# A change to a kernel

A Trainium2 kernel in Tile for eight cores. Each change is traced through the code before it is run; then its result is given, and at the end why.

## The inputs

From the reference program:

~~~python
kernel_name = 'mk_prb_d1_jaxref_r4_4d471f'
_drawn_inputs = setup_float32
def setup_float32(seed: int=0):
    np.random.seed(seed)
    _w = jnp.asarray
    def _L0_attn_setup():
        import jax, jax.numpy as jnp
        import numpy as np
        B, T, D, N, R = (2, 512, 256, 16, 64)
        key = jax.random.key(0)
        ks = jax.random.split(key, 8)
        sc = 0.02
        return {'x': jax.random.normal(ks[0], (B, T, D), jnp.float32), 'W_in': jax.random.normal(ks[1], (2 * D, D), jnp.float32) * sc, 'conv_w': jax.random.normal(ks[2], (D, 3), jnp.float32) * sc, 'W_x': jax.random.normal(ks[3], (R + 2 * N, D), jnp.float32) * sc, 'W_dt': jax.random.normal(ks[4], (D, R), jnp.float32) * sc, 'b_dt': jnp.ones((D,), jnp.float32), 'A_log': jnp.full((D, N), -2.0, jnp.float32), 'D_param': jnp.ones((D,), jnp.float32), 'W_C': jax.random.normal(ks[5], (D, N), jnp.float32) * sc, 'W_out': jax.random.normal(ks[6], (D, D), jnp.float32) * sc}
    _L0_attn_in = _L0_attn_setup()
    def _L0_ffn_setup():
        import jax, jax.numpy as jnp
        import numpy as np
        B, C, D = (2, 512, 256)
        I = 512
        E, K = (8, 2)
        CF = 1.25
        key = jax.random.key(0)
        k1, k2, k3, k4 = jax.random.split(key, 4)
        scale = 0.02
        return {'hidden_states': jax.random.normal(k1, (B, C, D), jnp.float32), 'Wg': jax.random.normal(k2, (E, D), jnp.float32) * scale, 'W1': jax.random.normal(k3, (E, D, 2 * I), jnp.float32) * scale, 'W2': jax.random.normal(k4, (E, I, D), jnp.float32) * scale}
    _L0_ffn_in = _L0_ffn_setup()
    _d = {'L0_attn_x': _L0_attn_in['x'], 'L0_attn_W_in': _L0_attn_in['W_in'], 'L0_attn_conv_w': _L0_attn_in['conv_w'], 'L0_attn_W_x': _L0_attn_in['W_x'], 'L0_attn_W_dt': _L0_attn_in['W_dt'], 'L0_attn_b_dt': _L0_attn_in['b_dt'], 'L0_attn_A_log': _L0_attn_in['A_log'], 'L0_attn_D_param': _L0_attn_in['D_param'], 'L0_attn_W_C': _L0_attn_in['W_C'], 'L0_attn_W_out': _L0_attn_in['W_out'], 'L0_ffn_Wg': _L0_ffn_in['Wg'], 'L0_ffn_W1': _L0_ffn_in['W1'], 'L0_ffn_W2': _L0_ffn_in['W2']}
    _x0 = _d['L0_attn_x']
    _d['L0_attn_x'] = jax.random.normal(jax.random.fold_in(jax.random.key(0), 1), (1, 4096, 256), dtype=_x0.dtype)
    del _x0
    return _d
def setup_float32(seed=0):
    import zlib
    import numpy as np
    out = dict(_drawn_inputs(seed))
    spreads = {'L0_attn_b_dt': (1.0, 0.6), 'L0_attn_A_log': (-2.0, 0.6), 'L0_attn_D_param': (1.0, 0.6)}
    factors = {'L0_attn_W_in': 8.0,
     'L0_attn_conv_w': 8.0,
     'L0_attn_W_x': 8.0,
     'L0_attn_W_C': 8.0,
     'L0_attn_W_out': 8.0,
     'L0_ffn_Wg': 29.056,
     'L0_ffn_W1': 25.376,
     'L0_ffn_W2': 25.32}
    for name, (base, spread) in spreads.items():
        noise = np.random.default_rng([zlib.crc32(name.encode()), seed]).standard_normal(out[name].shape)
        drawn = base * np.exp(spread * noise) if base else spread * noise
        out[name] = jnp.asarray(drawn.astype(out[name].dtype))
    for name, factor in factors.items():
        out[name] = (out[name] * factor).astype(out[name].dtype)
    return out
def setup_inputs():
    return {k: jnp.asarray(v).astype(jnp.bfloat16) for k, v in setup_float32(0).items()}
~~~

## The kernel

This version passes the check below.

~~~python
import math
from contextlib import ExitStack
import numpy as np
import ml_dtypes
import concourse.bass as bass
import concourse.tile as tile
from concourse import mybir
from concourse.expressions import smax, smin
AF = mybir.ActivationFunctionType
ALU = mybir.AluOpType
AX = mybir.AxisListType
BF = mybir.dt.bfloat16
I32 = mybir.dt.int32
U32 = mybir.dt.uint32
F32 = mybir.dt.float32
G8 = [list(range(8))]
T, D, E, CAP = 4096, 256, 8, 1280
NK = 4
CHK = T // NK
LN_EPS = 1e-5
DT_EPS = 1e-5
NCH = 5
def input_shard_spec():
    return {}
def _tables(nc):
    bf = ml_dtypes.bfloat16
    ident = np.eye(128, dtype=np.float32)
    upper = np.triu(np.ones((128, 128), np.float32), 1)
    sel = np.zeros((128, 2, 32), np.float32)
    for p in range(128):
        for h in range(2):
            sel[p, h, h * 16 + p // 8] = 1.0
    ramp = np.tile(np.arange(128, dtype=np.float32), (128, 1))
    cst = np.concatenate([ident, upper, sel.reshape(128, 64), ramp], axis=1)
    percore = np.zeros((8, 8, 2), np.float32)
    for c in range(8):
        for p in range(8):
            side, k = divmod(p, 4)
            gone = (side == 0 and k == 0 and c == 0) or (side == 1 and k == 3 and c == 7)
            percore[c, p, 0] = 0.0 if gone else 1.0
            percore[c, p, 1] = 1.0 if p < c else 0.0
    own = np.zeros((8, 128, NK + 1), np.float32)
    for c in range(8):
        own[c, :, 0:NK] = 1 + c * NK + np.arange(NK)
        own[c, :, NK] = np.arange(128)
    return (nc.inline_tensor(cst.astype(bf), name="cst_tab"),
            nc.inline_tensor(own, name="own_tab"),
            nc.inline_tensor(percore, name="percore_tab"))
def kernel(tc, ins, outs):
    nc = tc.nc
    out = outs[0]
    x = ins["L0_attn_x"]
    cst_d, own_d, pc_d = _tables(nc)
    V, S, PE, PL = nc.vector, nc.scalar, nc.tensor, nc.gpsimd
    groups = [(0, 1), (1, 4)]
    du_d = [nc.dram_tensor(f"du_d{i}", [16, 4, b - a, 8, 128], BF) for i, (a, b) in enumerate(groups)]
    x_d = nc.dram_tensor("x_d", [8, NK, 128, D], BF)
    y_d = nc.dram_tensor("y_d", [8, NCH, 2, 128, D], BF)
    b_d = [nc.dram_tensor(f"b_d{i}", [16, b - a, 8, 128], BF) for i, (a, b) in enumerate(groups)]
    pid = nc.sync.partition_id()
    with ExitStack() as st:
        st.enter_context(tc.manual_schedule())
        cp = st.enter_context(tc.tile_pool(name="const", bufs=1))
        wk = st.enter_context(tc.tile_pool(name="work", bufs=2))
        ps = st.enter_context(tc.tile_pool(name="ps", bufs=2, space=bass.MemoryType.PSUM))
        ph = st.enter_context(tc.tile_pool(name="ph", bufs=1, space=bass.MemoryType.PSUM))
        pacc = st.enter_context(tc.tile_pool(name="pacc", bufs=1, space=bass.MemoryType.PSUM))
        def pst(shape, dt, name):
            return ps.tile(shape, dt, name=name, tag="ps")
        ab = [0]
        def pht(shape, dt, name):
            ab[0] ^= 1
            return ph.tile(shape, dt, name=name, tag=f"ph{ab[0]}")
        warm = cp.tile([128, 512], BF, name="warm")
        V.memset(warm[:], 0.0)
        S.preload_act_table_set("natural_log_exp_and_others")
        x2 = x[0]
        xt = cp.tile([128, NK, D], BF, name="xt")
        xr = x2.rearrange("(k r) d -> r k d", k=NK)
        nc.sync.dma_start(xt[:], xr[bass.ds(pid * 128, 128)])
        win = cp.tile([128, 4, D], BF, name="win")
        S.dma_start(win[:], ins["L0_attn_W_in"][:, :].rearrange("(a p) d -> p a d", p=128))
        cst = cp.tile([128, 448], BF, name="cst")
        PL.dma_start(cst[:], cst_d[:, :])
        ident = cst[:, 0:128]
        upper = cst[:, 128:256]
        sel = cst[:, 256:320].rearrange("p (h m) -> p h m", h=2)
        ramp = cst[:, 320:448]
        cw = cp.tile([128, 2, 3], BF, name="cw")
        S.dma_start(cw[:], ins["L0_attn_conv_w"][:, :].rearrange("(a p) d -> p a d", p=128))
        hal = cp.tile([8, D], BF, name="hal")
        pc = cp.tile([8, 2], F32, name="pc")
        nc.sync.dma_start(pc[:], pc_d[bass.ds(pid, 1)].rearrange("o p c -> (o p) c"))
        nc.sync.dma_start(hal[0:1], x2[bass.ds(smax(pid * 128 - 1, 0), 1)])
        nc.sync.dma_start(hal[1:4], x2[bass.ds(pid * 128 + CHK - 1, 2 * CHK + 1)][0:2 * CHK + 1:CHK])
        nc.sync.dma_start(hal[4:7], x2[bass.ds(pid * 128 + 128, 2 * CHK + 1)][0:2 * CHK + 1:CHK])
        nc.sync.dma_start(hal[7:8], x2[bass.ds(smin(pid * 128 + 128 + 3 * CHK, T - 1), 1)])
        own = cp.tile([128, NK + 1], F32, name="own")
        wx = cp.tile([96, D], BF, name="wx")
        S.dma_start(wx[:], ins["L0_attn_W_x"][:, :])
        wg = cp.tile([8, D], BF, name="wg")
        nc.sync.dma_start(wg[:], ins["L0_ffn_Wg"][:, :])
        wdt = cp.tile([128, 2, 64], BF, name="wdt")
        PL.dma_start(wdt[:], ins["L0_attn_W_dt"][:, :].rearrange("(a p) d -> p a d", p=128))
        bdt = cp.tile([1, D], BF, name="bdt")
        PL.dma_start(bdt[:], ins["L0_attn_b_dt"][:][None])
        wc = cp.tile([128, 2, 128], BF, name="wc")
        PL.memset(wc[:], 0.0)
        PL.dma_start(wc[:, :, 96:112], ins["L0_attn_W_C"][:, :].rearrange("(a p) d -> p a d", p=128))
        alog = cp.tile([128, 2, 2], BF, name="alog")
        for h in range(2):
            for nh in range(2):
                nc.sync.dma_start(alog[:, h, nh:nh + 1],
                                  ins["L0_attn_A_log"][bass.ds(pid * 16 + h * 128, 16), nh * 8:nh * 8 + 8][:, :, None])
        dpr = cp.tile([128, 2], BF, name="dpr")
        PL.dma_start(dpr[:], ins["L0_attn_D_param"][:].rearrange("(a p) -> p a", p=128))
        wout = cp.tile([128, 2, D], BF, name="wout")
        PL.dma_start(wout[:], ins["L0_attn_W_out"][:, :].rearrange("(a p) d -> p a d", p=128))
        nc.sync.dma_start(own[:], own_d[bass.ds(pid, 1)].rearrange("o p c -> (o p) c"))
        w1 = cp.tile([128, 2, 1024], BF, name="w1")
        w2 = cp.tile([128, 4, D], BF, name="w2")
        ones = cp.tile([128, 512], BF, name="ones")
        PL.memset(ones[:], 1.0)
        cbias = cp.tile([128, 1], F32, name="cbias")
        V.memset(cbias[:], LN_EPS)
        mv = cp.tile([128, NK + 1, 2], F32, name="mv")
        V.memset(mv[:, 0], 1.0)
        wxT = cp.tile([128, 2, 112], BF, name="wxT")
        V.memset(wxT[:], 0.0)
        cwf = cp.tile([128, 2, 3], F32, name="cwf")
        V.tensor_copy(cwf[:], cw[:])
        dg = cp.tile([128, 2, 3, 128], BF, name="dg")
        for a in range(2):
            for j in range(3):
                V.tensor_scalar(dg[:, a, j], ident, cwf[:, a, j:j + 1], None, op0=ALU.mult)
        def transposes(src_views):
            pt = pst([128, 8, 128], BF, "pt")
            for q, v in enumerate(src_views):
                PE.transpose(pt[:, q], v, ident)
            return pt
        def spin(n):
            dum = pst([128, 512], F32, "dum")
            for _ in range(n):
                PE.matmul(dum[:], warm[:, 0:128], warm[:], start=True, stop=True)
        spin(8)
        wcT = cp.tile([128, 2, 2, 3, 128], BF, name="wcT")
        pws = []
        for dk in range(2):
            pw = pht([128, 2, 512], F32, "pw")
            for a in range(2):
                PE.matmul(pw[:, a, 0:384], win[:, a, dk * 128:dk * 128 + 128], dg[:, a].rearrange("p j e -> p (j e)"), start=True, stop=True)
            pws.append(pw)
        S.copy(wcT[:, 0].rearrange("p a j e -> p a (j e)"), pws[0][:, :, 0:384])
        wdT = cp.tile([64, 2, 128], BF, name="wdT")
        wgT = cp.tile([128, 2, 8], BF, name="wgT")
        stt = cp.tile([128, NK + 1, 6], F32, name="stt")
        lnv = cp.tile([128, NK + 1], F32, name="lnv")
        rstd = cp.tile([128, NK + 1], F32, name="rstd")
        xn = cp.tile([128, NK, D], BF, name="xn")
        hn = cp.tile([8, D], BF, name="hn")
        xnT = cp.tile([128, 2, NK, 132], BF, name="xnT")
        def stats(k):
            V.bn_stats(stt[:, k + 1], xt[:, k])
            V.bn_aggr(mv[:, k + 1], stt[:, k + 1])
        def norm(k):
            V.tensor_scalar(xn[:, k], xt[:, k], mv[:, k + 1, 0:1], rstd[:, k + 1:k + 2], op0=ALU.subtract, op1=ALU.mult)
        def rs(q0, q1):
            S.activation(lnv[:, q0:q1], mv[:, q0:q1, 1], AF.Ln, bias=cbias[:])
            S.activation(rstd[:, q0:q1], lnv[:, q0:q1], AF.Exp, scale=-0.5)
        xs = cp.tile([128, 2, 512], BF, name="xs")
        xd = cp.tile([112, 512], BF, name="xd")
        du = [cp.tile([128, 4, b - a, 128], BF, name=f"du{i}") for i, (a, b) in enumerate(groups)]
        xT = cp.tile([128, NK, 2, 128], BF, name="xT")
        wzT = cp.tile([128, 2, 2, 128], BF, name="wzT")
        woT = cp.tile([128, 2, 2, 128], BF, name="woT")
        wcpT = cp.tile([128, 2, 128], BF, name="wcpT")
        sz = cp.tile([128, NK, D], BF, name="sz")
        class Coll:
            def __init__(self, stream, outs_):
                self.ctx = tc.collective(replica_groups=G8, shared_outs=outs_, sems=1, stream=stream)
                self.cc = self.ctx.__enter__()
                self.outs, self.n = outs_, 0
            def send(self, o, i, **kw):
                self.n += self.cc.remote_dma_broadcast_einops(o, i, remote_sem=self.cc.sems[0], **kw)
            def done(self):
                self.cc.wait_inc(self.cc.sems[0], self.n, acquire=self.outs)
                self.ctx.__exit__(None, None, None)
        def conv(g, part=None, pcv=None):
            k0, k1 = groups[g]
            w = (k1 - k0) * 128
            if pcv is None:
                pcv = pht([128, 2, 512], F32, "pcv")
            for a in (range(2) if part is None else (part,)):
                i = 0
                for j in range(3):
                    for dk in range(2):
                        PE.matmul(pcv[:, a, 0:w], wcT[:, dk, a, j], xnT[:, dk, k0:k1, 1 + j:129 + j], start=(i == 0), stop=(i == 5))
                        i += 1
            if part != 0:
                S.activation(xs[:, :, k0 * 128:k1 * 128], pcv[:, :, 0:w], AF.Silu)
            return pcv
        pds = {}
        def xdbl(g):
            k0, k1 = groups[g]
            cs, w = slice(k0 * 128, k1 * 128), (k1 - k0) * 128
            pxd = pst([112, 512], F32, "pxd")
            for a in range(2):
                PE.matmul(pxd[:, 0:w], wxT[:, a], xs[:, a, cs], start=(a == 0), stop=(a == 1))
            V.tensor_copy(xd[:, cs], pxd[:, 0:w])
            pd = pht([128, 2, 512], F32, "pd")
            for a in range(2):
                PE.matmul(pd[:, a, 0:w], bdt[:, a * 128:a * 128 + 128], ones[0:1, 0:w], start=True, stop=False)
                PE.matmul(pd[:, a, 0:w], wdT[:, a], xd[0:64, cs], start=False, stop=True)
            pds[g] = pd
        def dtu(g, part):
            k0, k1 = groups[g]
            cs, w = slice(k0 * 128, k1 * 128), (k1 - k0) * 128
            duf = du[g][:].rearrange("p q k t -> p q (k t)")
            if part == 0:
                pds[g] = (pds[g], wk.tile([128, 2, 384], F32, name="sp", bufs=1))
                S.activation(pds[g][1][:, :, 0:w], pds[g][0][:, :, 0:w], AF.Softplus)
                return
            sp = pds[g][1]
            V.tensor_scalar(duf[:, 0:2], sp[:, :, 0:w], DT_EPS, None, op0=ALU.add)
            V.tensor_tensor(duf[:, 2:4], duf[:, 0:2], xs[:, :, cs], op=ALU.mult)
        def fw(g, cc):
            k0, k1 = groups[g]
            cc.send(b_d[g][:], xd[64:80, k0 * 128:k1 * 128].rearrange("p (k t) -> p k t", k=k1 - k0), repeat="R n k t -> S n k R t")
            cc.send(du_d[g][:], du[g][:], rearrange="R (S a) q k t -> S a q k R t")
            cc.done()
        ld = {}
        def big(name):
            return wk.tile([128, 2, CHK], BF, name=name, bufs=3)
        def c_load(k):
            g = 0 if k < 1 else 1
            kk = k - groups[g][0]
            dtb, ub, bb = big("dtb"), big("ub"), big("bb")
            for nh in range(2):
                nc.sync.dma_start(dtb[:, nh], du_d[g][:, nh, kk].rearrange("a r t -> a (r t)")[:, None].to_broadcast([16, 8, CHK]))
                nc.sync.dma_start(bb[:, nh], b_d[g][nh * 8:nh * 8 + 8, kk].rearrange("n r t -> n (r t)")[None].to_broadcast([16, 8, CHK]))
                nc.sync.dma_start(ub[:, nh], du_d[g][:, 2 + nh, kk].rearrange("a r t -> a (r t)")[:, None].to_broadcast([16, 8, CHK]))
            ld[k] = (dtb, ub, bb)
        stats(0)
        early = pacc.tile([128, 8, 128], BF, name="early", tag="b1")
        for k in range(NK):
            for dk in range(2):
                PE.transpose(early[:, 2 * k + dk], xt[:, k, dk * 128:dk * 128 + 128], ident)
        pw_ = pst([128, 8, 128], BF, "pw_")
        for a in range(2):
            PE.transpose(pw_[:, a, 0:96], wx[:, a * 128:a * 128 + 128], ident[0:96, 0:96])
            PE.transpose(pw_[0:64, 2 + a], wdt[:, a], ident)
        late = pacc.tile([128, 8, 128], BF, name="late", tag="b0")
        for dk in range(2):
            for a in range(2):
                PE.transpose(late[:, 2 * dk + a], win[:, 2 + a, dk * 128:dk * 128 + 128], ident)
                PE.transpose(late[:, 4 + 2 * dk + a], wout[:, a, dk * 128:dk * 128 + 128], ident)
        spin(5)
        stats(1)
        stats(2)
        V.tensor_scalar(hal[:], hal[:], pc[:, 0:1], None, op0=ALU.mult)
        V.bn_stats(stt[0:8, 0], hal[:])
        V.bn_aggr(mv[0:8, 0], stt[0:8, 0])
        rs(0, 2)
        S.copy(wcT[:, 1].rearrange("p a j e -> p a (j e)"), pws[1][:, :, 0:384])
        stats(3)
        rs(2, 5)
        S.copy(wxT[:, :, 0:80], pw_[:, 0:2, 0:80])
        S.copy(wxT[:, :, 96:112], pw_[:, 0:2, 80:96])
        S.copy(wdT[:], pw_[0:64, 2:4])
        S.preload_act_table_set("silu_and_others")
        norm(0)
        V.tensor_scalar(hn[:], hal[:], mv[0:8, 0, 0:1], rstd[0:8, 0:1], op0=ALU.subtract, op1=ALU.mult)
        pxn = pht([128, 8, 128], BF, "pxn")
        for dk in range(2):
            PE.transpose(pxn[:, dk], xn[:, 0, dk * 128:dk * 128 + 128], ident)
            PE.transpose(pxn[:, 2 + dk, 0:8], hn[:, dk * 128:dk * 128 + 128], ident[0:8, 0:8])
        spin(2)
        V.tensor_copy(xnT[:, :, 0, 2:130], pxn[:, 0:2])
        V.tensor_copy(xnT[:, :, :, 1], pxn[:, 2:4, 0:4])
        V.tensor_copy(xnT[:, :, :, 130], pxn[:, 2:4, 4:8])
        cfw = Coll("fw", [du_d[0][:], b_d[0][:]])
        for k in range(1, NK):
            norm(k)
        V.tensor_copy(wzT[:].rearrange("p a b d -> p (a b) d"), late[:, 0:4])
        V.tensor_copy(woT[:].rearrange("p a b d -> p (a b) d"), late[:, 4:8])
        conv(0)
        pt = transposes([xn[:, k, dk * 128:dk * 128 + 128] for dk in range(2) for k in range(1, NK)])
        spin(2)
        S.preload_act_table_set("softplus")
        xdbl(0)
        V.tensor_copy(xnT[:, :, 1:NK, 2:130], pt[:, 0:6].rearrange("p (a k) t -> p a k t", a=2))
        V.tensor_copy(xT[:].rearrange("p k a t -> p (k a) t"), early[:])
        dtu(0, 0)
        S.preload_act_table_set("silu_and_others")
        dtu(0, 1)
        fw(0, cfw)
        c_load(0)
        pw_ = pst([128, 4, 128], BF, "pw_")
        for a in range(2):
            PE.transpose(pw_[:, a, 0:8], wg[:, a * 128:a * 128 + 128], ident[0:8, 0:8])
            PE.transpose(pw_[:, 2 + a], wc[:, a], ident)
        V.tensor_copy(wgT[:], pw_[:, 0:2, 0:8])
        V.tensor_copy(wcpT[:], pw_[:, 2:4])
        pcv = conv(1, 0)
        lps = pst([128, NK + 1, 8], F32, "lps")
        for k in range(NK):
            for dk in range(2):
                PE.matmul(lps[:, k], xT[:, k, dk], wgT[:, dk], start=(dk == 0), stop=(dk == 1))
        for dk in range(2):
            PE.matmul(lps[:, NK], ones[:, 0:128], wgT[:, dk], start=(dk == 0), stop=(dk == 1))
        conv(1, 1, pcv)
        sw = cp.tile([128, 8], F32, name="sw")
        lg = cp.tile([128, NK, 8], F32, name="lg")
        tmp = cp.tile([128, NK, 8], F32, name="tmp")
        sh = [128, NK, 8]
        V.tensor_copy(sw[:], lps[:, NK])
        V.tensor_tensor(tmp[:], sw[:, None, :].to_broadcast(sh), mv[:, 1:NK + 1, 0:1].to_broadcast(sh), op=ALU.mult)
        V.tensor_tensor(lg[:], lps[:, 0:NK], tmp[:], op=ALU.subtract)
        V.tensor_tensor(lg[:], lg[:], rstd[:, 1:NK + 1, None].to_broadcast(sh), op=ALU.mult)
        top = cp.tile([128, NK, 8], F32, name="top")
        for k in range(NK):
            V.max(top[:, k], lg[:, k])
        wh = cp.tile([128, NK, 8], U32, name="wh")
        for k in range(NK):
            V.max_index(wh[:, k], top[:, k], lg[:, k])
        e2 = cp.tile([128, NK, 2], F32, name="e2")
        V.tensor_copy(e2[:], wh[:, :, 0:2])
        sh4 = [128, NK, 2, 8]
        oh = cp.tile(sh4, F32, name="oh")
        V.tensor_tensor(oh[:], ramp[:, None, None, 0:8].to_broadcast(sh4), e2[:, :, :, None].to_broadcast(sh4), op=ALU.is_equal)
        mask = cp.tile([128, NK, 8], BF, name="mask")
        V.tensor_tensor(mask[:], oh[:, :, 0], oh[:, :, 1], op=ALU.add)
        cps = pst([1, 32], F32, "cps")
        PE.matmul(cps[:], ones[:, 0:1], mask[:].rearrange("p k e -> p (k e)"), start=True, stop=True)
        g2 = cp.tile([128, NK, 2], F32, name="g2")
        V.tensor_tensor(g2[:, :, 1], top[:, :, 1], top[:, :, 0], op=ALU.subtract)
        V.tensor_scalar(g2[:, :, 0], g2[:, :, 1], -1.0, None, op0=ALU.mult)
        S.activation(g2[:], g2[:], AF.Tanh, scale=0.5)
        cnt = cp.tile([1, 32], BF, name="cnt")
        V.tensor_copy(cnt[:], cps[:])
        cnts = cp.tile([8, NK, 8], BF, name="cnts")
        cc = Coll("cnt", [cnts[:]])
        cc.send(cnts[:].rearrange("r k e -> r (k e)"), cnt[:], repeat="R p f -> S (R p) f")
        cc.done()
        cx = Coll("xall", [x_d[:]])
        cx.send(x_d[:], xn[:], repeat="R p k d -> S R k p d")
        cx.done()
        PL.dma_start(w1[:], ins["L0_ffn_W1"][bass.ds(nc.gpsimd.partition_id(), 1)].rearrange("o (k p) f -> p (o k) f", p=128))
        PL.dma_start(w2[:], ins["L0_ffn_W2"][bass.ds(nc.gpsimd.partition_id(), 1)].rearrange("o (k p) f -> p (o k) f", p=128))
        for q in range(2):
            pz = pst([128, 2, 256], F32, "pz") if q else pht([128, 2, 256], F32, "pz")
            for k in range(2):
                for dk in range(2):
                    PE.matmul(pz[:, k], xnT[:, dk, 2 * q + k, 2:130], wzT[:, dk].rearrange("p a e -> p (a e)"), start=(dk == 0), stop=(dk == 1))
            S.activation(sz[:, 2 * q:2 * q + 2], pz[:], AF.Silu)
        S.preload_act_table_set("softplus")
        cfw = Coll("fw", [du_d[1][:], b_d[1][:]])
        xdbl(1)
        dtu(1, 0)
        S.preload_act_table_set("exp_and_others")
        sc = cp.tile([128, 2, 2], F32, name="sc")
        S.activation(sc[:], alog[:], AF.Exp)
        S.mul(sc[:], sc[:], -1.0)
        dpf = cp.tile([128, 2], F32, name="dpf")
        V.tensor_copy(dpf[:], dpr[:])
        cm = cp.tile([128, 2, 512], BF, name="cm")
        dxs = cp.tile([128, 2, 512], BF, name="dxs")
        for a in range(2):
            V.tensor_scalar(dxs[:, a], xs[:, a], dpf[:, a:a + 1], None, op0=ALU.mult)
        acc = cp.tile([8, NK, 8], F32, name="acc")
        preb = cp.tile([8, NK, 8], BF, name="preb")
        acf = cp.tile([8, NK, 8], BF, name="acf")
        acl = cp.tile([8, NK, 8], BF, name="acl")
        gp = {}
        def gate_a():
            V.tensor_scalar(g2[:], g2[:], 0.5, 0.5, op0=ALU.mult, op1=ALU.add)
            V.tensor_scalar(e10[:], e2[:], float(CAP // 128), None, op0=ALU.mult)
            V.tensor_scalar(ecap[:], e2[:], float(CAP), None, op0=ALU.mult)
            V.memset(acc[:, 0], 0.0)
            for k in range(1, NK):
                V.tensor_tensor(acc[:, k], acc[:, k - 1], cnts[:, k - 1], op=ALU.add)
            V.tensor_scalar(preb[:], cnts[:], pc[:, 1:2], None, op0=ALU.mult)
            V.tensor_copy(acf[:], acc[:])
            V.tensor_tensor(acl[:], acc[:], acf[:], op=ALU.subtract)
            pps = pst([128, 32], F32, "pps")
            PE.matmul(pps[:], upper, mask[:].rearrange("p k e -> p (k e)"), start=True, stop=False)
            for i, t_ in enumerate((preb, acf, acl)):
                PE.matmul(pps[:], ones[0:8, 0:128], t_[:].rearrange("p k e -> p (k e)"), start=False, stop=(i == 2))
            gp["pps"] = pps
        s8 = [128, NK, 2]
        e10, ecap, pos, lof, col, far, keep, yix = (cp.tile(s8, F32, name=n_) for n_ in ("e10", "ecap", "pos", "lof", "col", "far", "keep", "yix"))
        posi, loi = (cp.tile(s8, I32, name=n_) for n_ in ("posi", "loi"))
        yiu = cp.tile(s8, U32, name="yiu")
        lhot = cp.tile([128, NK, 2, 128], BF, name="lhot")
        rhot = cp.tile([128, NK, 2, 2, 80], BF, name="rhot")
        tab = cp.tile([128, 8, 2, 10], BF, name="tab")
        tabr = cp.tile([128, 8, 20], BF, name="tabr")
        tsum = cp.tile([128, 20], F32, name="tsum")
        xix = cp.tile([128, 10], F32, name="xix")
        xiu = cp.tile([128, 10], U32, name="xiu")
        def gate_b():
            V.tensor_tensor(oh[:], oh[:], gp["pps"][:].rearrange("p (k e) -> p k e", k=NK)[:, :, None].to_broadcast(sh4), op=ALU.mult)
            V.tensor_reduce(pos[:], oh[:], axis=AX.X, op=ALU.add)
            V.tensor_copy(posi[:], pos[:])
            V.tensor_scalar(loi[:], posi[:], 127, None, op0=ALU.bitwise_and)
            V.tensor_copy(lof[:], loi[:])
            V.tensor_tensor(col[:], pos[:], lof[:], op=ALU.subtract)
            V.scalar_tensor_tensor(col[:], col[:], 1.0 / 128, e10[:], op0=ALU.mult, op1=ALU.add)
            V.tensor_scalar(far[:], pos[:], float(CAP), 1000.0, op0=ALU.is_ge, op1=ALU.mult)
            V.tensor_tensor(col[:], col[:], far[:], op=ALU.add)
            tps = pst([128, 2, 8, 10], F32, "tps")
            for k in range(NK):
                for c in range(2):
                    V.tensor_scalar(lhot[:, k, c], ramp, lof[:, k, c:c + 1], None, op0=ALU.is_equal)
                    V.tensor_scalar(rhot[:, k, c, 0], ramp[:, 0:80], col[:, k, c:c + 1], own[:, NK:NK + 1], op0=ALU.is_equal, op1=ALU.mult)
                    V.tensor_scalar(rhot[:, k, c, 1], ramp[:, 0:80], col[:, k, c:c + 1], own[:, k:k + 1], op0=ALU.is_equal, op1=ALU.mult)
                    PE.matmul(tps[:].rearrange("p v e h -> p (v e h)"), lhot[:, k, c], rhot[:, k, c].rearrange("p v f -> p (v f)"),
                              start=(k + c == 0), stop=(k == NK - 1 and c == 1))
            S.copy(tab[:].rearrange("p e v h -> p v e h"), tps[:])
            ct = Coll("tab", [tabr[:]])
            ct.send(tabr[:], tab[:].rearrange("p e v h -> p e (v h)"), rearrange="R p S c -> S p R c")
            ct.done()
        def gate_c():
            V.tensor_reduce(tsum[:], tabr[:].rearrange("p r c -> p c r"), axis=AX.X, op=ALU.add)
            V.scalar_tensor_tensor(xix[:], tsum[:, 10:20], 128.0, tsum[:, 0:10], op0=ALU.mult, op1=ALU.add)
            V.tensor_scalar(xiu[:], xix[:], -128.0, 0.0, op0=ALU.add, op1=ALU.max)
        def gate_d():
            V.tensor_scalar(keep[:], pos[:], float(CAP), None, op0=ALU.is_lt)
            V.tensor_tensor(g2[:], g2[:], keep[:], op=ALU.mult)
            V.tensor_tensor(yix[:], pos[:], ecap[:], op=ALU.add)
            V.tensor_tensor(yiu[:], yix[:], keep[:], op=ALU.mult)
            for k in range(NK):
                for c in range(2):
                    S.activation(gdg[:, k, c], ident, AF.Copy, scale=g2[:, k, c:c + 1])
        gdg = cp.tile([128, NK, 2, 128], BF, name="gdg")
        oacc = [pacc.tile([128, 2, D], F32, name=f"oacc{q}", tag=f"b{q}") for q in range(2)]
        for q in range(2):
            PE.matmul(oacc[q][:], ident, xt[:, 2 * q:2 * q + 2], start=True, stop=False, skip_group_check=True)
        xgs, hins, pjs, hhs = {}, {}, {}, {}
        def m_gather(c):
            xg = wk.tile([128, 2, D], BF, name="xg", bufs=5)
            for i in range(2):
                PL.indirect_dma_start(out=xg[:, i], out_offset=None, in_=x_d[:].rearrange("r k p d -> (r k p) d"),
                                      in_offset=bass.IndirectOffsetOnAxis(ap=xiu[:, 2 * c + i:2 * c + i + 1], axis=0))
            xgs[c] = xg
        def m_tr(c):
            pt = pst([128, 2, 2, 128], BF, "ptr")
            for dk in range(2):
                for i in range(2):
                    PE.transpose(pt[:, dk, i], xgs[c][:, i, dk * 128:dk * 128 + 128], ident)
            xgs[c] = wk.tile([128, 2, 256], BF, name="xgT", bufs=3)
            S.copy(xgs[c][:], pt[:].rearrange("p k i t -> p k (i t)"))
        def m_half(c, o, tag):
            p = ph.tile([128, 4, 256], F32, name="p" + tag, tag=tag)
            for f in range(4):
                for dk in range(2):
                    PE.matmul(p[:, f], w1[:, dk, o + f * 128:o + f * 128 + 128], xgs[c][:, dk], start=(dk == 0), stop=(dk == 1))
            return p
        def m_inp(c):
            hins[c] = wk.tile([128, 4, 256], BF, name="hin", bufs=3)
            S.activation(hins[c][:], m_half(c, 0, "ph0")[:], AF.Gelu)
        def m_gate(c):
            pjs[c] = m_half(c, 512, "ph1")
        def m_mul(c):
            hhs[c] = wk.tile([128, 4, 256], BF, name="hh", bufs=2)
            V.tensor_tensor(hhs[c][:], pjs.pop(c)[:], hins.pop(c)[:], op=ALU.mult)
        def m_out(c):
            po = pst([128, 2, D], F32, "pom")
            for i in range(2):
                for f in range(4):
                    PE.matmul(po[:, i], hhs[c][:, f, i * 128:i * 128 + 128], w2[:, f], start=(f == 0), stop=(f == 3))
            yo = wk.tile([128, 2, D], BF, name="yo", bufs=2)
            S.copy(yo[:], po[:])
            cy = Coll("y", [y_d[:, c]])
            cy.send(y_d[:, c], yo[:], repeat="R p i d -> S R i p d")
            cy.done()
        ygs = {}
        def y_gather(k):
            yg = wk.tile([128, 2, D], BF, name="yg", bufs=4)
            for c in range(2):
                PL.indirect_dma_start(out=yg[:, c], out_offset=None, in_=y_d[:].rearrange("r c i p d -> (r c i p) d"),
                                      in_offset=bass.IndirectOffsetOnAxis(ap=yiu[:, k, c:c + 1], axis=0))
            ygs[k] = yg
        def y_comb(k):
            for c in range(2):
                PE.matmul(oacc[k // 2][:, k % 2], gdg[:, k, c], ygs[k][:, c], start=False, stop=False, skip_group_check=True)
        sprev, ats, bxs = {}, {}, {}
        def c_exp(k, i0=0, i1=4):
            for i in range(i0, i1):
                h, nh = divmod(i, 2)
                at = wk.tile([128, CHK], F32, name="at", bufs=8)
                S.activation(at[:], ld[k][0][:, h], AF.Exp, scale=sc[:, h, nh:nh + 1])
                ats[k, i] = at
        def c_bx(n):
            k, i = divmod(n, 4)
            h, nh = divmod(i, 2)
            bx = wk.tile([128, CHK], BF, name="bx", bufs=8)
            (V if n < 8 else PL).tensor_tensor(bx[:], ld[k][1][:, h], ld[k][2][:, nh], op=ALU.mult)
            bxs[k, i] = bx
        def c_scan(k, i):
            s = wk.tile([128, CHK], BF, name=f"s{i}")
            init = sprev[k - 1, i][:, CHK - 1:CHK] if k else 0.0
            V.tensor_tensor_scan(s[:], ats[k, i][:], bxs[k, i][:], init, op0=ALU.mult, op1=ALU.add)
            sprev[k, i] = s
        srs, pos_ = {}, {}
        sums = {}
        def c_pe(k):
            sums[k] = [pst([32, 512], F32, "pss") for _ in range(2)]
            for i in range(4):
                for q in range(2):
                    PE.matmul(sums[k][q][:], sel[:, i // 2], sprev[k, i][:, q * 512:q * 512 + 512], start=(i == 0), stop=(i == 3))
        def c_sum(k):
            ss = wk.tile([32, 8, 128], BF, name="ss")
            for q in range(2):
                o = sums[k][q][:]
                S.copy(ss[:, 4 * q:4 * q + 4].rearrange("p r t -> p (r t)"), o)
            sr = cp.tile([128, 2, 128], BF, name=f"sr{k}")
            cb = Coll("bw", [sr[:]])
            cb.send(sr[:], ss[:], rearrange="R (h a) S t -> S (R a) h t", sizes={"h": 2})
            cb.done()
            srs[k] = sr
        def c_fin(k):
            y = wk.tile([128, 2, 128], BF, name="y")
            kt = slice(k * 128, k * 128 + 128)
            V.tensor_tensor(y[:], srs[k][:], cm[:, :, kt], op=ALU.mult)
            V.tensor_tensor(y[:], y[:], dxs[:, :, kt], op=ALU.add)
            pos_[k] = pst([128, 256], F32, "po")
            for a in range(2):
                PE.matmul(pos_[k][:], y[:, a], woT[:, a].rearrange("p a e -> p (a e)"), start=(a == 0), stop=(a == 1))
        def c_res(k):
            res = wk.tile([128, 256], F32, name="res", bufs=4)
            V.tensor_tensor(res[:], pos_.pop(k)[:], sz[:, k], op=ALU.mult)
            return res
        ob = cp.tile([128, NK, D], BF, name="ob")
        def out_all():
            ogs = [wk.tile([128, 8, D], BF, name="og", tag="dtb" if k < 2 else "ub", bufs=3) for k in range(NK)]
            ctx = tc.collective(replica_groups=G8, shared_outs=[og[:] for og in ogs], sems=NK, stream="out")
            cc = ctx.__enter__()
            for k in range(NK):
                if k == NK - 1:
                    c_fin(k)
                    rss[k] = c_res(k)
                V.tensor_tensor(ob[:, k], oacc[k // 2][:, k % 2], rss[k][:], op=ALU.add)
                cc.remote_dma_broadcast_einops(ogs[k][:], ob[:, k], remote_sem=cc.sems[k], repeat="R p f -> S p R f")
            for k in range(NK):
                cc.wait_inc(cc.sems[k], 16, acquire=[ogs[k][:]])
            ctx.__exit__(None, None, None)
            for k in range(NK):
                nc.sync.dma_start(out[0, k * CHK:(k + 1) * CHK].rearrange("(r p) d -> p r d", p=128), ogs[k][:])
        def cmat(a):
            pC = pst([128, 512], F32, "pC")
            PE.matmul(pC[:], wcpT[96:112, a], xd[96:112], start=True, stop=True, tile_position=(96, 0))
            S.copy(cm[:, a], pC[:])
        nb = [0]
        def bx(n=1):
            for _ in range(n):
                if nb[0] < 16:
                    c_bx(nb[0])
                    nb[0] += 1
        def sums_of(k):
            c_pe(k)
            c_sum(k)
        rss = {}
        c_exp(0)
        gate_a()
        dtu(1, 1)
        fw(1, cfw)
        gate_b()
        c_load(1)
        c_load(2)
        bx()
        c_scan(0, 0)
        bx()
        gate_c()
        for c in range(NCH):
            m_gather(c)
        c_scan(0, 1)
        bx()
        c_scan(0, 2)
        bx()
        gate_d()
        c_scan(0, 3)
        sums_of(0)
        c_exp(1)
        cmat(0)
        cmat(1)
        c_exp(2)
        m_tr(0)
        m_tr(1)
        m_inp(0)
        m_gate(0)
        m_inp(1)
        c_load(3)
        bx()
        c_scan(1, 0)
        bx()
        c_scan(1, 1)
        m_mul(0)
        m_gate(1)
        bx(4)
        m_out(0)
        m_tr(2)
        m_inp(2)
        c_scan(1, 2)
        m_mul(1)
        m_gate(2)
        m_out(1)
        m_tr(3)
        m_inp(3)
        c_scan(1, 3)
        m_mul(2)
        m_gate(3)
        bx(2)
        m_out(2)
        m_tr(4)
        m_inp(4)
        sums_of(1)
        c_scan(2, 0)
        m_mul(3)
        m_gate(4)
        m_out(3)
        c_scan(2, 1)
        m_mul(4)
        bx(2)
        m_out(4)
        c_exp(3)
        c_fin(0)
        rss[0] = c_res(0)
        c_scan(2, 2)
        bx(2)
        for k in range(NK):
            y_gather(k)
        c_scan(2, 3)
        c_fin(1)
        rss[1] = c_res(1)
        bx(2)
        c_scan(3, 0)
        sums_of(2)
        c_scan(3, 1)
        c_scan(3, 2)
        for k in range(NK):
            y_comb(k)
        c_scan(3, 3)
        sums_of(3)
        c_fin(2)
        rss[2] = c_res(2)
        out_all()
~~~

## The check

Each version is built for the chip and then run in the instruction-level simulator with its race detector on. The run must end, and the outputs must be finite and agree with the reference within bounds. A version can fail by a data race, a semaphore race, a deadlock, NaN or inf, wrong values, a read of memory that it has not written, or a refusal by the build. The simulator fills memory that was never written with NaN and refuses most reads of bytes that still belong to an earlier tile. Tile gives a tile its slot at its first write; tiles of one tag take their slots in the order in which the code first writes them, while other ready work may be reordered; a deadlock over slots is found when the kernel is built.

## Change 1, to the kernel above

~~~diff
--- before.py
+++ after.py
@@ -11,6 +11,7 @@
 AX = mybir.AxisListType
 BF = mybir.dt.bfloat16
 I32 = mybir.dt.int32
+F16 = mybir.dt.float16
 U32 = mybir.dt.uint32
 F32 = mybir.dt.float32
 G8 = [list(range(8))]
@@ -39,10 +40,10 @@
             gone = (side == 0 and k == 0 and c == 0) or (side == 1 and k == 3 and c == 7)
             percore[c, p, 0] = 0.0 if gone else 1.0
             percore[c, p, 1] = 1.0 if p < c else 0.0
-    own = np.zeros((8, 128, NK + 1), np.float32)
+    own = np.zeros((8, 128, NK), np.float32)
     for c in range(8):
-        own[c, :, 0:NK] = 1 + c * NK + np.arange(NK)
-        own[c, :, NK] = np.arange(128)
+        for k in range(NK):
+            own[c, :, k] = c * 512 + k * 128 + np.arange(128) - 2048
     return (nc.inline_tensor(cst.astype(bf), name="cst_tab"),
             nc.inline_tensor(own, name="own_tab"),
             nc.inline_tensor(percore, name="percore_tab"))
@@ -95,7 +96,7 @@
         nc.sync.dma_start(hal[1:4], x2[bass.ds(pid * 128 + CHK - 1, 2 * CHK + 1)][0:2 * CHK + 1:CHK])
         nc.sync.dma_start(hal[4:7], x2[bass.ds(pid * 128 + 128, 2 * CHK + 1)][0:2 * CHK + 1:CHK])
         nc.sync.dma_start(hal[7:8], x2[bass.ds(smin(pid * 128 + 128 + 3 * CHK, T - 1), 1)])
-        own = cp.tile([128, NK + 1], F32, name="own")
+        own = cp.tile([128, NK], F32, name="own")
         wx = cp.tile([96, D], BF, name="wx")
         S.dma_start(wx[:], ins["L0_attn_W_x"][:, :])
         wg = cp.tile([8, D], BF, name="wg")
@@ -176,14 +177,19 @@
         wcpT = cp.tile([128, 2, 128], BF, name="wcpT")
         sz = cp.tile([128, NK, D], BF, name="sz")
         class Coll:
-            def __init__(self, stream, outs_):
-                self.ctx = tc.collective(replica_groups=G8, shared_outs=outs_, sems=1, stream=stream)
+            def __init__(self, stream, outs_, extra=()):
+                self.extra, self.m = list(extra), 0
+                self.ctx = tc.collective(replica_groups=G8, shared_outs=outs_ + self.extra, sems=2 if extra else 1, stream=stream)
                 self.cc = self.ctx.__enter__()
                 self.outs, self.n = outs_, 0
             def send(self, o, i, **kw):
                 self.n += self.cc.remote_dma_broadcast_einops(o, i, remote_sem=self.cc.sems[0], **kw)
+            def send_extra(self, o, i, **kw):
+                self.m += self.cc.remote_dma_broadcast_einops(o, i, remote_sem=self.cc.sems[1], **kw)
             def done(self):
                 self.cc.wait_inc(self.cc.sems[0], self.n, acquire=self.outs)
+                if self.extra:
+                    self.cc.wait_inc(self.cc.sems[1], self.m, acquire=self.extra)
                 self.ctx.__exit__(None, None, None)
         def conv(g, part=None, pcv=None):
             k0, k1 = groups[g]
@@ -278,9 +284,10 @@
         V.tensor_copy(xnT[:, :, 0, 2:130], pxn[:, 0:2])
         V.tensor_copy(xnT[:, :, :, 1], pxn[:, 2:4, 0:4])
         V.tensor_copy(xnT[:, :, :, 130], pxn[:, 2:4, 4:8])
-        cfw = Coll("fw", [du_d[0][:], b_d[0][:]])
+        cfw = Coll("fw", [du_d[0][:], b_d[0][:]], extra=[x_d[:, 0:2]])
         for k in range(1, NK):
             norm(k)
+        cfw.send_extra(x_d[:, 0:2], xn[:, 0:2], repeat="R p k d -> S R k p d")
         V.tensor_copy(wzT[:].rearrange("p a b d -> p (a b) d"), late[:, 0:4])
         V.tensor_copy(woT[:].rearrange("p a b d -> p (a b) d"), late[:, 4:8])
         conv(0)
@@ -342,11 +349,9 @@
         cc = Coll("cnt", [cnts[:]])
         cc.send(cnts[:].rearrange("r k e -> r (k e)"), cnt[:], repeat="R p f -> S (R p) f")
         cc.done()
-        cx = Coll("xall", [x_d[:]])
-        cx.send(x_d[:], xn[:], repeat="R p k d -> S R k p d")
+        cx = Coll("xall", [x_d[:, 2:4]])
+        cx.send(x_d[:, 2:4], xn[:, 2:4], repeat="R p k d -> S R k p d")
         cx.done()
-        PL.dma_start(w1[:], ins["L0_ffn_W1"][bass.ds(nc.gpsimd.partition_id(), 1)].rearrange("o (k p) f -> p (o k) f", p=128))
-        PL.dma_start(w2[:], ins["L0_ffn_W2"][bass.ds(nc.gpsimd.partition_id(), 1)].rearrange("o (k p) f -> p (o k) f", p=128))
         for q in range(2):
             pz = pst([128, 2, 256], F32, "pz") if q else pht([128, 2, 256], F32, "pz")
             for k in range(2):
@@ -391,12 +396,11 @@
         e10, ecap, pos, lof, col, far, keep, yix = (cp.tile(s8, F32, name=n_) for n_ in ("e10", "ecap", "pos", "lof", "col", "far", "keep", "yix"))
         posi, loi = (cp.tile(s8, I32, name=n_) for n_ in ("posi", "loi"))
         yiu = cp.tile(s8, U32, name="yiu")
-        lhot = cp.tile([128, NK, 2, 128], BF, name="lhot")
-        rhot = cp.tile([128, NK, 2, 2, 80], BF, name="rhot")
-        tab = cp.tile([128, 8, 2, 10], BF, name="tab")
-        tabr = cp.tile([128, 8, 20], BF, name="tabr")
-        tsum = cp.tile([128, 20], F32, name="tsum")
-        xix = cp.tile([128, 10], F32, name="xix")
+        lhot = cp.tile([128, NK, 2, 128], F16, name="lhot")
+        rhot = cp.tile([128, NK, 2, 80], F16, name="rhot")
+        tab = cp.tile([128, 8, 10], F16, name="tab")
+        tabr = cp.tile([128, 8, 10], F16, name="tabr")
+        tsum = cp.tile([128, 10], F32, name="tsum")
         xiu = cp.tile([128, 10], U32, name="xiu")
         def gate_b():
             V.tensor_tensor(oh[:], oh[:], gp["pps"][:].rearrange("p (k e) -> p k e", k=NK)[:, :, None].to_broadcast(sh4), op=ALU.mult)
@@ -408,27 +412,26 @@
             V.scalar_tensor_tensor(col[:], col[:], 1.0 / 128, e10[:], op0=ALU.mult, op1=ALU.add)
             V.tensor_scalar(far[:], pos[:], float(CAP), 1000.0, op0=ALU.is_ge, op1=ALU.mult)
             V.tensor_tensor(col[:], col[:], far[:], op=ALU.add)
-            tps = pst([128, 2, 8, 10], F32, "tps")
+            tps = pst([128, 80], F32, "tps")
             for k in range(NK):
                 for c in range(2):
+                    PL.tensor_scalar(rhot[:, k, c], ramp[:, 0:80], col[:, k, c:c + 1], own[:, k:k + 1], op0=ALU.is_equal, op1=ALU.mult)
                     V.tensor_scalar(lhot[:, k, c], ramp, lof[:, k, c:c + 1], None, op0=ALU.is_equal)
-                    V.tensor_scalar(rhot[:, k, c, 0], ramp[:, 0:80], col[:, k, c:c + 1], own[:, NK:NK + 1], op0=ALU.is_equal, op1=ALU.mult)
-                    V.tensor_scalar(rhot[:, k, c, 1], ramp[:, 0:80], col[:, k, c:c + 1], own[:, k:k + 1], op0=ALU.is_equal, op1=ALU.mult)
-                    PE.matmul(tps[:].rearrange("p v e h -> p (v e h)"), lhot[:, k, c], rhot[:, k, c].rearrange("p v f -> p (v f)"),
-                              start=(k + c == 0), stop=(k == NK - 1 and c == 1))
-            S.copy(tab[:].rearrange("p e v h -> p v e h"), tps[:])
+                    PE.matmul(tps[:], lhot[:, k, c], rhot[:, k, c], start=(k + c == 0), stop=(k == NK - 1 and c == 1))
+            S.copy(tab[:].rearrange("p e h -> p (e h)"), tps[:])
+        def tab_send():
             ct = Coll("tab", [tabr[:]])
-            ct.send(tabr[:], tab[:].rearrange("p e v h -> p e (v h)"), rearrange="R p S c -> S p R c")
+            ct.send(tabr[:], tab[:], rearrange="R p S c -> S p R c")
             ct.done()
         def gate_c():
             V.tensor_reduce(tsum[:], tabr[:].rearrange("p r c -> p c r"), axis=AX.X, op=ALU.add)
-            V.scalar_tensor_tensor(xix[:], tsum[:, 10:20], 128.0, tsum[:, 0:10], op0=ALU.mult, op1=ALU.add)
-            V.tensor_scalar(xiu[:], xix[:], -128.0, 0.0, op0=ALU.add, op1=ALU.max)
+            V.tensor_scalar(xiu[:], tsum[:], 2048.0, None, op0=ALU.add)
         def gate_d():
             V.tensor_scalar(keep[:], pos[:], float(CAP), None, op0=ALU.is_lt)
             V.tensor_tensor(g2[:], g2[:], keep[:], op=ALU.mult)
             V.tensor_tensor(yix[:], pos[:], ecap[:], op=ALU.add)
             V.tensor_tensor(yiu[:], yix[:], keep[:], op=ALU.mult)
+        def gate_e():
             for k in range(NK):
                 for c in range(2):
                     S.activation(gdg[:, k, c], ident, AF.Copy, scale=g2[:, k, c:c + 1])
@@ -495,7 +498,7 @@
             k, i = divmod(n, 4)
             h, nh = divmod(i, 2)
             bx = wk.tile([128, CHK], BF, name="bx", bufs=8)
-            (V if n < 8 else PL).tensor_tensor(bx[:], ld[k][1][:, h], ld[k][2][:, nh], op=ALU.mult)
+            (PL if n in (1, 2) or n >= 8 else V).tensor_tensor(bx[:], ld[k][1][:, h], ld[k][2][:, nh], op=ALU.mult)
             bxs[k, i] = bx
         def c_scan(k, i):
             s = wk.tile([128, CHK], BF, name=f"s{i}")
@@ -504,15 +507,20 @@
             sprev[k, i] = s
         srs, pos_ = {}, {}
         sums = {}
-        def c_pe(k):
-            sums[k] = [pst([32, 512], F32, "pss") for _ in range(2)]
-            for i in range(4):
+        def c_pe(k, i0=0, i1=4):
+            if i0 == 0:
+                if k == NK - 1:
+                    both = ph.tile([32, 2, 512], F32, name="pss3", tag="ph0")
+                    sums[k] = [both[:, 0], both[:, 1]]
+                else:
+                    sums[k] = [pst([32, 512], F32, "pss")[:] for _ in range(2)]
+            for i in range(i0, i1):
                 for q in range(2):
-                    PE.matmul(sums[k][q][:], sel[:, i // 2], sprev[k, i][:, q * 512:q * 512 + 512], start=(i == 0), stop=(i == 3))
+                    PE.matmul(sums[k][q], sel[:, i // 2], sprev[k, i][:, q * 512:q * 512 + 512], start=(i == 0), stop=(i == 3))
         def c_sum(k):
             ss = wk.tile([32, 8, 128], BF, name="ss")
             for q in range(2):
-                o = sums[k][q][:]
+                o = sums[k][q]
                 S.copy(ss[:, 4 * q:4 * q + 4].rearrange("p r t -> p (r t)"), o)
             sr = cp.tile([128, 2, 128], BF, name=f"sr{k}")
             cb = Coll("bw", [sr[:]])
@@ -560,57 +568,73 @@
         def sums_of(k):
             c_pe(k)
             c_sum(k)
+        def w_load():
+            nc.sync.dma_start(w1[:], ins["L0_ffn_W1"][bass.ds(pid, 1)].rearrange("o (k p) f -> p (o k) f", p=128))
+            nc.sync.dma_start(w2[:], ins["L0_ffn_W2"][bass.ds(pid, 1)].rearrange("o (k p) f -> p (o k) f", p=128))
+        def outp(k):
+            V.tensor_tensor(ob[:, k], oacc[k // 2][:, k % 2], rss[k][:], op=ALU.add)
+            og = wk.tile([128, 8, D], BF, name="og", tag="dtb" if k < 2 else "ub", bufs=3)
+            co = Coll("out", [og[:]])
+            co.send(og[:], ob[:, k], repeat="R p f -> S p R f")
+            co.done()
+            nc.sync.dma_start(out[0, k * CHK:(k + 1) * CHK].rearrange("(r p) d -> p r d", p=128), og[:])
+        def fin(k):
+            c_fin(k)
+            rss[k] = c_res(k)
         rss = {}
         c_exp(0)
         gate_a()
         dtu(1, 1)
         fw(1, cfw)
+        bx()
         gate_b()
+        bx()
+        tab_send()
         c_load(1)
+        w_load()
         c_load(2)
-        bx()
+        c_exp(1)
         c_scan(0, 0)
-        bx()
         gate_c()
+        bx()
         for c in range(NCH):
             m_gather(c)
         c_scan(0, 1)
         bx()
+        gate_d()
         c_scan(0, 2)
-        bx()
-        gate_d()
         c_scan(0, 3)
+        m_tr(0)
         sums_of(0)
-        c_exp(1)
         cmat(0)
         cmat(1)
+        m_tr(1)
         c_exp(2)
-        m_tr(0)
-        m_tr(1)
+        bx(2)
         m_inp(0)
         m_gate(0)
         m_inp(1)
+        c_scan(1, 0)
+        bx(2)
         c_load(3)
-        bx()
-        c_scan(1, 0)
-        bx()
         c_scan(1, 1)
         m_mul(0)
         m_gate(1)
-        bx(4)
+        bx(2)
         m_out(0)
         m_tr(2)
         m_inp(2)
         c_scan(1, 2)
         m_mul(1)
         m_gate(2)
+        bx()
         m_out(1)
         m_tr(3)
         m_inp(3)
         c_scan(1, 3)
         m_mul(2)
         m_gate(3)
-        bx(2)
+        bx()
         m_out(2)
         m_tr(4)
         m_inp(4)
@@ -618,30 +642,37 @@
         c_scan(2, 0)
         m_mul(3)
         m_gate(4)
+        bx()
         m_out(3)
         c_scan(2, 1)
         m_mul(4)
-        bx(2)
+        bx()
         m_out(4)
         c_exp(3)
-        c_fin(0)
-        rss[0] = c_res(0)
+        gate_e()
+        fin(0)
         c_scan(2, 2)
         bx(2)
         for k in range(NK):
             y_gather(k)
         c_scan(2, 3)
-        c_fin(1)
-        rss[1] = c_res(1)
-        bx(2)
+        fin(1)
         c_scan(3, 0)
         sums_of(2)
+        for k in range(2):
+            y_comb(k)
         c_scan(3, 1)
+        outp(0)
+        c_pe(3, 0, 2)
+        for k in range(2, NK):
+            y_comb(k)
         c_scan(3, 2)
-        for k in range(NK):
-            y_comb(k)
+        outp(1)
+        c_pe(3, 2, 3)
+        fin(2)
         c_scan(3, 3)
-        sums_of(3)
-        c_fin(2)
-        rss[2] = c_res(2)
-        out_all()
+        c_pe(3, 3, 4)
+        c_sum(3)
+        outp(2)
+        fin(3)
+        outp(3)
~~~

### Trace

1. The hunks in order.
 - `F16` is added. `own` shrinks to [128,4] and holds `c*512 + k*128 + p - 2048`.
 - `Coll` gains `extra`, a second semaphore and `send_extra`.
 - The first `cfw` also sends `x_d[:, 0:2]`; "xall" keeps `x_d[:, 2:4]`. The PL loads of w1 and w2 go.
 - `lhot`, `rhot`, `tab`, `tabr` become fp16 with one value plane; `xix` goes.
 - `gate_b` builds `rhot` on PL; `tab_send` and `gate_e` are split out; `gate_c` has two instructions.
 - bx products 1 and 2 move to PL.
 - `c_pe` takes a range; for k=3 it uses `pss3` in tag ph0.
 - `w_load` on sync, `outp` with one "out" collective per k, and `fin` are new. The final order changes.

2. Do the new table values survive fp16? The range is 0-2048 = -2048 up to 7*512+3*128+127-2048 = 2047. Every integer of magnitude up to 2048 is exact in fp16. Each (expert, slot) has at most one token, because pos is unique per expert, so the matmul sum and the sum over eight ranks each have one nonzero term. `V.tensor_scalar(xiu[:], tsum[:], 2048.0, ...)` gives r*512+k*128+p, the row of `"r k p d -> (r k p) d"`. For core 4, k=0, p=0 the value is 0 and the index 2048, which is right.

3. What of empty slots? They sum to 0 and gather row 2048, a written row. Their outputs are not selected: `yiu` is pos+ecap for kept tokens and 0 for dropped ones, whose g2 is 0. For a dropped token col is at least 1000, outside the 80 columns. No index in `xiu` leaves 0..4095.

4. Operands. `PL.tensor_scalar` reads ramp, col and own, all SBUF, and writes SBUF, so the rule that GpSimd has no PSUM port is met. Both pointer scalars are F32. The matmul has fp16 on both sides and F32 PSUM output [128,80]; `S.copy` reads PSUM and writes SBUF fp16. `tsum` is F32, so the reduction is not accumulated in low precision. `own` is loaded by `own_d[bass.ds(pid, 1)]`, now [128,4] on both sides.

5. Is each x_d row written and acquired before the gather? Core sends: k=0,1 by `send_extra`, after `norm(0)` and the loop `norm(1..3)`; k=2,3 by "xall". `done` waits `sems[0]` for n with `acquire=self.outs`, then `sems[1]` for m with `acquire=self.extra`. The two sends count on separate semaphores, so neither can fill the other's wait. `cfw.done` runs in `fw(0, cfw)`, and `cx.done` precedes the gathers. Both halves are acquired, and the regions are disjoint in k. The second "fw" object has no extra, so `sems=1` and m is unused.

6. Does w1 arrive before use? `w_load` follows `c_load(1)` on sync with sync's own `pid`; the first reader is `m_inp(0)`, later in the code, with Tile tracking the tile. Shapes equal the removed ones. No old wait goes missing, as the old loads had none of their own.

7. bx order. Positions: 0 after `fw(1, cfw)`, 1 after gate_b, 2 after gate_c, 3 after scan(0,1), 4-5 before `m_inp(0)`, 6-7 after scan(1,0), 8-9 after `m_gate(1)`, 10 after `m_gate(2)`, 11 after `m_gate(3)`, 12 after `m_gate(4)`, 13 after `m_mul(4)`, 14-15 after scan(2,2). That is 16. Scan (0,1) needs 1, scan (0,2) needs 2, scan (0,3) needs 3, scan (1,0) needs 4, (1,1) needs 5, (2,0) needs 8, (3,0) needs 12: each is emitted earlier. With 8 slots, bx 8 needs scan(0,0) done, bx 12 needs scan(1,0), bx 15 needs scan(1,3); all precede.

8. `at` slots: c_exp(0) and c_exp(1) fill 8; c_exp(2) follows scans (0,0..3) and c_exp(3) follows scan(1,3). `ld` slots: c_load(3) retakes k=0, whose readers c_exp(0) and bx 0-3 are earlier. For `s{i}` with 2 slots, scan(2,i) follows `sums_of(1)`, past `sums_of(0)`, and scan(3,i) retakes k=1's slots after `sums_of(1)`. No slot cycle appears.

9. Can PL and V block each other? PL: eight rhot, bx 1, then bx 2, then gathers. V: col, lhot, scan(0,0), gate_c, scan(0,1), scan(0,2). The gathers need xiu from gate_c, which needs the tab exchange, which needs rhot and the tab copy; on S that copy stands ahead of c_exp(1). scan(0,2) needs bx 2, ahead of the gathers on PL. c_exp(1) needs c_load(1), which needs only fw(1). Every edge points backward in code order, on every core alike.

10. PSUM. ps holds 2 banks, ph0 and ph1 two each (4 KiB), pacc two: 8. `pss3` [32,2,512] F32 is 4096 B per partition in ph0, so it fits, and each half is its own bank, so the two `start=(i == 0)` groups do not clear each other. Its predecessor in ph0 is m_inp(4), read by Gelu earlier. Calls (0,2), (2,3), (3,4) cover i=0..3 once, with start at 0 and stop at 3; in between, PE writes oacc and po in other banks, and the Trainium skill puts a first matmul's bit clearing at its own bank and quadrants.

11. The ps ring near the end: pom(4), po(0), po(1), pss, pss for k=2, po(2), po(3). Each po is released by c_res inside the same `fin`; the pss pair is released by c_sum(2) before `fin(2)`. Mid-kernel: ptr(0), pss, pss, pC, pC, ptr(1); each copy out comes before the tile two later. This closes.

12. `outp(0)` reads oacc[0] after y_comb(0) and (1), while y_comb(2) and (3) write oacc[1], another bank. outp(2) follows those. rss[0..3] are each set by a `fin` before its outp. gdg is written by gate_e after gate_d and before y_comb.

13. og slots: dtb has four loads, so og0 and og1 retake k=1 and k=2, read by c_exp(1) and c_exp(2); og2 and og3 retake ub of k=1 and k=2, read by bx 4-11. Could a peer write before the local readers finish? `Coll("out", [og[:]])` names og as a shared output, so the peers' writes wait for its ready signal, as with each collective here. Four successive one-semaphore collectives per stream match the form of "y" and "bw"; each waits its own count. The allocation inside `tc.collective` is not printed.

14. Space: `own`, the table tiles and `xix` shrink and no SBUF tile is added; no sum is needed.

15. Forecast: no failing step was found. The riskiest new access is the gather of `x_d` rows k=0,1, which arrive by the early send; `self.cc.wait_inc(self.cc.sems[1], self.m, acquire=self.extra)` closes it. The remaining doubt lies in a two-semaphore collective on "fw" and in the builder's acceptance of the PL `tensor_scalar`. The version is expected to pass.

Verdict before the run: it passes the check (chance of passing: 84 in 100).

### Result

The version passed the check.

## Why change 1 passed

A near version deadlocked:

~~~text
concourse.bass_interp.DeadlockException: Deadlock detected!
Tile po_1060 (needed by I-1061, InstMatmult from kernel.py::533) is waiting for a slot of tag 'ps' of pool 'ps' (bufs=2); all of that tag's slots are held by pss_1036, pss_1037.
If the tiles on a line above must be live at the same time, raise bufs= for their tag or give some of them another tag.
Core 0, ins I-1062, InstMatmult from kernel.py::533 deadlocked waiting for instruction I-1061, InstMatmult from kernel.py::533 to start in instruction I-1062
Core 0, ins I-1064, InstTensorTensor from kernel.py::536 deadlocked waiting for instruction I-1062, InstMatmult from kernel.py::533 to complete in instruction I-1064
[cut]
~~~

From that version to this one:

~~~diff
--- before.py
+++ after.py
@@ -510,12 +510,16 @@
         def c_pe(k, i0=0, i1=4):
             if i0 == 0:
-                sums[k] = [pst([32, 512], F32, "pss") for _ in range(2)]
+                if k == NK - 1:
+                    both = ph.tile([32, 2, 512], F32, name="pss3", tag="ph0")
+                    sums[k] = [both[:, 0], both[:, 1]]
+                else:
+                    sums[k] = [pst([32, 512], F32, "pss")[:] for _ in range(2)]
             for i in range(i0, i1):
                 for q in range(2):
-                    PE.matmul(sums[k][q][:], sel[:, i // 2], sprev[k, i][:, q * 512:q * 512 + 512], start=(i == 0), stop=(i == 3))
+                    PE.matmul(sums[k][q], sel[:, i // 2], sprev[k, i][:, q * 512:q * 512 + 512], start=(i == 0), stop=(i == 3))
         def c_sum(k):
             ss = wk.tile([32, 8, 128], BF, name="ss")
             for q in range(2):
-                o = sums[k][q][:]
+                o = sums[k][q]
                 S.copy(ss[:, 4 * q:4 * q + 4].rearrange("p r t -> p (r t)"), o)
             sr = cp.tile([128, 2, 128], BF, name=f"sr{k}")
~~~

The place most likely to break is the last partial sum, which this change spreads over three calls: `c_pe(3, 0, 2)`, `c_pe(3, 2, 3)`, `c_pe(3, 3, 4)`. `fin(2)` stands between the second and third and takes a `po` tile from tag `ps`, which has two slots.

In the near version the k=3 sums came from `pst([32, 512], F32, "pss")` twice, filling both slots. They are freed only by the copies of `c_sum(3)`, which need the matmuls of `c_pe(3, 3, 4)`. Those are written after the `po` matmuls of `fin(2)`, and under `tc.manual_schedule()` TensorE issues its instructions in the order written. So `po` waits for its own successors. The message reports that wait: `po_1060` waits for a slot of tag 'ps', and both are held by `pss_1036`, `pss_1037`. It does not print k, but only the k=3 pair is held across a `po` tile, that of `fin(2)`, and the repair moves that pair alone.

`ph.tile([32, 2, 512], F32, name="pss3", tag="ph0")` takes the long-lived sums out of `ps`. Their last neighbour in `ph0`, the tile of `m_inp(4)`, is read by its Gelu long before. Two halves of 2048 B fill the tag's 4096 B, one bank each. `ps` then holds only short-lived tiles: the k=2 pair is released by `c_sum(2)` before `fin(2)`. The rule is in the code and the message.

On a chip. No chip run of this version is shown, and a pass in the simulator leaves that open.

The trace in hindsight. The forecast was right, and steps 10 and 11 decided it: `pss3` goes to ph0, and the ps ring ends with the k=2 pair, po(2), po(3). Step 5 is false in "`done` waits `sems[0]` for n": `wait_inc` executes nothing there; it declares the count, and later accesses to the acquired buffers wait. Its conclusion stands, since both halves of `x_d` are acquired. Step 13 is false in the same way in "each waits its own count": each collective declares its own count, and the later read of its `og` waits. The counts of steps 2, 7, 8, 10 and 13 recompute. Step 13 left the collective's inside open, as not printed. The result settles for the build and the simulator both doubts of step 15: the two-semaphore "fw" collective and `PL.tensor_scalar`.

To carry over. Under `tc.manual_schedule()`, when an accumulation is split so that its PSUM tiles stay live across other matmuls, check that no matmul written between its parts needs a slot of the same tag while those tiles hold all of them, since TensorE, which keeps the written order, cannot reach the later parts that must run before a slot is freed.
